# A change to a kernel

A Trainium2 kernel in raw Bass. Each change is traced through the code before it is run; then its result is given, and at the end why.

## The inputs

From the reference program:

~~~python
kernel_name = 'mk_macaron_d1_jaxref_r8_6e67dc'
_drawn_inputs = setup_inputs
def setup_inputs(seed: int=0):
    np.random.seed(seed)
    _w = jnp.asarray
    def _L0_attn_setup():
        import jax, jax.numpy as jnp
        import numpy as np
        import math
        B, S, D_IN, D_KQ, D_OUT = (4, 256, 128, 128, 128)
        key = jax.random.key(seed)
        ks = jax.random.split(key, 7)
        sc = 0.02
        return {'x': jax.random.normal(ks[0], (B, S, D_IN), jnp.float32), 'Wq': jax.random.normal(ks[1], (D_KQ, D_IN), jnp.float32) * sc, 'bq': jax.random.normal(ks[2], (D_KQ,), jnp.float32) * sc, 'Wk': jax.random.normal(ks[3], (D_KQ, D_IN), jnp.float32) * sc, 'bk': jax.random.normal(ks[4], (D_KQ,), jnp.float32) * sc, 'Wv': jax.random.normal(ks[5], (D_OUT, D_IN), jnp.float32) * sc, 'bv': jax.random.normal(ks[6], (D_OUT,), jnp.float32) * sc}
    _L0_attn_in = _L0_attn_setup()
    def _L0_ffn_setup():
        import jax, jax.numpy as jnp
        import numpy as np
        N_HEADS = 4
        key = jax.random.key(seed)
        k1, k2, k3, k4 = jax.random.split(key, 4)
        dmodel, n_experts, expert_size = (128, 64, 128)
        B, S = (4, 256)
        x = jax.random.normal(k1, (B, S, dmodel), dtype=jnp.float32)
        expert_sel = jax.random.normal(k2, (n_experts, dmodel), dtype=jnp.float32) * dmodel ** (-0.5)
        keys = jax.random.normal(k3, (n_experts, dmodel, expert_size), dtype=jnp.float32) * dmodel ** (-0.5)
        values = jax.random.normal(k4, (n_experts, expert_size, dmodel), dtype=jnp.float32) * (n_experts * expert_size) ** (-0.5)
        return {'x': x, 'expert_sel': expert_sel, 'keys': keys, 'values': values}
    _L0_ffn_in = _L0_ffn_setup()
    _d = {'L0_attn_x': _L0_attn_in['x'], 'L0_attn_Wq': _L0_attn_in['Wq'], 'L0_attn_bq': _L0_attn_in['bq'], 'L0_attn_Wk': _L0_attn_in['Wk'], 'L0_attn_bk': _L0_attn_in['bk'], 'L0_attn_Wv': _L0_attn_in['Wv'], 'L0_attn_bv': _L0_attn_in['bv'], 'L0_ffn_expert_sel': _L0_ffn_in['expert_sel'], 'L0_ffn_keys': _L0_ffn_in['keys'], 'L0_ffn_values': _L0_ffn_in['values']}
    _x0 = _d['L0_attn_x']
    _d['L0_attn_x'] = jax.random.normal(jax.random.fold_in(jax.random.key(seed), 1), (4, 1024, 128), dtype=_x0.dtype)
    del _x0
    return _d
def setup_inputs(seed=0):
    import zlib
    import numpy as np
    out = dict(_drawn_inputs(seed))
    spreads = {}
    factors = {'L0_attn_Wq': 8.0, 'L0_attn_bq': 22.081, 'L0_attn_Wk': 8.0, 'L0_attn_bk': 64.0}
    for name, (base, spread) in spreads.items():
        noise = np.random.default_rng([zlib.crc32(name.encode()), seed]).standard_normal(out[name].shape)
        drawn = base * np.exp(spread * noise) if base else spread * noise
        out[name] = jnp.asarray(drawn.astype(out[name].dtype))
    for name, factor in factors.items():
        out[name] = (out[name] * factor).astype(out[name].dtype)
    return out
~~~

## The kernel

This version passes the check below. Parts that the changes do not touch are left out, as marked.

~~~python
import concourse.bass as bass
from concourse import mybir
from contextlib import ExitStack
import math
class SelfSync:
    def __init__(self, eng, sem):
        self.eng, self.sem, self.count, self.loop_part = eng, sem, 0, None
    def did(self, instruction):
        instruction.then_inc(self.sem, 1)
        self.count += 1
    def wait(self):
        self.eng.wait_ge(self.sem, self.count if self.loop_part is None else self.loop_part + self.count)
def moe_attention_macaron_kernel(nc, x, Wq, bq, Wk, bk, Wv, bv, expert_sel, keys, values, out):
    fp32, bf16 = mybir.dt.float32, mybir.dt.bfloat16
    i32, u32 = mybir.dt.int32, mybir.dt.uint32
    ALU, ACT, AX = mybir.AluOpType, mybir.ActivationFunctionType, mybir.AxisListType
    P = 128
    B, S, D = x.shape
    E = keys.shape[0]
    TOP = 4
    NT = B * S // P
    HALVES = 2
    HT = NT // HALVES
    ROUTES = 2 * HALVES
    CH = 4
    RC = HT // CH
    BT = S // P
    BC = BT // CH
    SG = 4
    NG = -(-(HT * TOP + E - 1) // SG)
    SLOTS = NG * SG * P
    UN = 4
    YR = 8
    LAG = UN // 2
    EPS = 1e-5
    SCALE = 1.0 / math.sqrt(D)
    NEVER = -3.0e38
    NONE = -200.0
    LOGIT_CAP = 17.5
    ROUTE_BASE = [0, RC, 2 * RC + 2 * BC, 3 * RC + 4 * BC]
    ATT_BASE = [2 * RC, 3 * RC + 2 * BC]
# ... lines 42 to 44 left out
    with ctx:
        def sb(name, shape, dt=fp32):
            return ctx.enter_context(nc.sbuf_tensor(name, shape, dt))
        def pb(name, shape, dt=fp32):
            return ctx.enter_context(nc.psum_tensor(name, shape, dt))
        def sem(name):
            return ctx.enter_context(nc.semaphore(name))
        Xs = [nc.dram_tensor(f"sorted_in_{h}", [SLOTS, D], fp32).ap() for h in range(HALVES)]
        Ys = [nc.dram_tensor(f"sorted_out_{h}", [SLOTS, D], fp32).ap() for h in range(HALVES)]
        Xs_g = [a.rearrange("(g q p) d -> g p q d", q=SG, p=P) for a in Xs]
        Ys_g = [a.rearrange("(g q p) d -> g p q d", q=SG, p=P) for a in Ys]
        res = sb("res", [P, NT, D])
        xln = sb("xln", [P, NT, D])
# ... lines 58 to 68 left out
        before = sb("before", [P, P], bf16)
# ... lines 70 to 84 left out
        stats = sb("stats", [P, 2, CH, 6])
        msum, mdif, dev2, mean, mdif2, var = (sb(n, [P, 2, CH]) for n in ("msum", "mdif", "dev2", "mean", "mdif2", "var"))
        lnv = sb("lnv", [P, 2, CH])
        shift = sb("shift", [P, 2, CH])
        rstd = sb("rstd", [P, 2, CH])
        nT = sb("nT", [P, 2, CH * P])
        QT = sb("QT", [P, 2, S])
        KT = sb("KT", [P, 2, S])
        V = xin[:, :, :, :].rearrange("p u q d -> p (u q) d").rearrange("p (a b) d -> p a b d", a=2)
        Pm = sb("Pm", [P, 2, S])
        PT = sb("PT", [P, 2, S])
# ... lines 96 to 125 left out
        bank45 = pb("bank45", [P, 2, 512])
        bank67 = pb("bank67", [P, 2, 512])
        def turned_place(r, c):
            if r < HALVES:
                return bank01[:, c % 2, :]
            return bank45[:, 0, :] if c == 2 else bank01[:, 1, :]
        def logits_place(r, c):
            if r < HALVES:
                return bank23[:, c % 2, :]
            return (bank45, bank67)[c % 2][:, 1, :]
# ... lines 136 to 147 left out
        w_ready = sem("w_ready")
        stats_ready = sem("stats_ready")
        ln_ready = sem("ln_ready")
        rstd_ready = sem("rstd_ready")
        shift_ready = sem("shift_ready")
        normed = sem("normed")
        turned = sem("turned")
        nT_ready = sem("nT_ready")
        chunk_mm = sem("chunk_mm")
        logits_out = sem("logits_out")
        top_ready = sem("top_ready")
        gate_exp = sem("gate_exp")
        gates_ready = sem("gates_ready")
# ... lines 161 to 168 left out
        pos_ready = sem("pos_ready")
        scattered = [sem(f"scattered{h}") for h in range(HALVES)]
# ... lines 171 to 189 left out
        z_added = sem("z_added")
        dve_self = sem("dve_self")
        out_stored = sem("out_stored")
        block = ctx.enter_context(nc.Block())
        def tile_of(buf, t):
            return buf[:, bass.ds(t, 1), :].rearrange("p o d -> p (o d)")
        def skewed(eng, r, step, lo=-2):
            for g in range(lo, 0):
                step(g, r * NG + g, g)
            if r == 0:
                for g in range(UN):
                    step(g, g, g)
            first_turn = 1 if r == 0 else 0
            with eng.Fori(first_turn, NG // UN - 1) as i:
                for u in range(UN):
                    step(None, i * UN + (r * NG + u), u)
            for g in range(NG - UN, NG):
                step(g, r * NG + g, g)
        @block.sync
        def _(sp):
            def load_x(c):
                sp.dma_start(res[:, c * CH:(c + 1) * CH, :], x_t[:, c * CH:(c + 1) * CH, :]).then_inc(x_in[c], 16)
            def load_weights():
                for j, w in enumerate((Wq, Wk, Wv)):
                    sp.dma_start(w_in[:, j, :], w).then_inc(w_loaded, 16)
                sp.dma_start(bq_c[:, :], bq.rearrange("(p o) -> p o", o=1)).then_inc(w_loaded, 16)
                sp.dma_start(bk_c[:, :], bk.rearrange("(p o) -> p o", o=1)).then_inc(w_loaded, 16)
                sp.dma_start(bv_r[:, :], bv.rearrange("(o d) -> o d", o=1).to_broadcast([P, D])).then_inc(w_loaded, 16)
# ... lines 218 to 232 left out
            def scatter_done(r):
                sp.wait_ge(scattered[r % HALVES], 16 * TOP * HT * (r // HALVES + 1))
# ... lines 235 to 237 left out
                def load(g, n, s, h=h):
                    if not isinstance(n, int) or n >= UN:
                        sp.wait_ge(slots_turned, n - (UN - 1))
                    sp.dma_start(xin[:, s, :, :], Xs_g[h][bass.ds(g, 1)].rearrange("o p q d -> (o p) q d")
                                 if not isinstance(g, int) else Xs_g[h][g]).then_inc(xin_loaded[s], 16)
                def store(g, n, s):
                    sp.wait_ge(y_ready, n + 1)
                    sp.dma_start(Ys_g[h][bass.ds(g, 1)].rearrange("o p q d -> (o p) q d")
                                 if not isinstance(g, int) else Ys_g[h][g],
                                 yout[:, s, :, :]).then_inc(y_stored[s], 16)
# ... lines 248 to 275 left out
        def _(gp):
# ... lines 277 to 296 left out
            def scatter(r):
# ... lines 298 to 302 left out
                for t in range(h * HT, (h + 1) * HT):
                    if t % CH == 0:
                        gp.wait_ge(pos_ready, r * RC + t % HT // CH + 1)
                    for k in range(TOP):
                        nc.gpsimd.indirect_dma_start(
                            out=Xs[h], out_offset=bass.IndirectOffsetOnAxis(ap=pos[:, t, k:k + 1], axis=0),
                            in_=xln[:, t, :], in_offset=None).then_inc(scattered[h], 16)
            def gather(r):
                h = r % HALVES
# ... lines 312 to 330 left out
        def _(pe):
            def turn_sel():
                pe.wait_ge(sel_loaded, 16)
                nc.tensor.transpose(bank67[:, 0, 0:E], w_in[0:E, 3, :], ident[0:E, 0:E]).then_inc(sel_turned, 1)
            def turn_weights():
                pe.wait_ge(w_loaded, 16 * 6)
                pe.wait_ge(owner_ready, 1)
                for j in range(3):
                    last = nc.tensor.transpose(bank67[:, 0, j * P:(j + 1) * P], w_in[:, j, :], ident[:, :])
                last.then_inc(w_turned, 1)
            def turn_chunk(idx, to, tile0):
                pe.wait_ge(normed, idx + 1)
                if idx >= 2:
                    pe.wait_ge(nT_ready, idx - 1)
                for q in range(CH):
                    last = nc.tensor.transpose(to[:, q * P:(q + 1) * P], xln[:, tile0 + q, :], ident[:, :])
                last.then_inc(turned, 1)
            def route_turn(r, c):
                turn_chunk(ROUTE_BASE[r] + c, turned_place(r, c), (r % HALVES) * HT + c * CH)
            def route_logits(r, c):
                pe.wait_ge(nT_ready, ROUTE_BASE[r] + c + 1)
                if r * RC + c >= 2:
                    pe.wait_ge(logits_out, r * RC + c - 1)
                to = logits_place(r, c)
                for q in range(CH):
                    last = nc.tensor.matmul(to[:, q * E:(q + 1) * E], nT[:, c % 2, q * P:(q + 1) * P],
                                            wT[:, 3, 0:E], start=True, stop=True)
                last.then_inc(chunk_mm, 1)
            def route(r):
                if r >= HALVES:
                    route_turn(r, RC - 1)
                    route_logits(r, RC - 1)
                else:
                    if r == 0:
                        pe.wait_ge(const_ready, 11)
                    for c in range(RC + 1):
                        if c < RC:
                            route_turn(r, c)
                        if r == 0 and c == 0:
                            turn_sel()
                            pe.wait_ge(sel_ready, 1)
                        if c >= 1:
                            route_logits(r, c - 1)
                if r == 1:
                    pe.wait_ge(w_ready, 1)
                pe.wait_ge(runs_ready, r + 1)
                nc.tensor.matmul(bank67[0:E, 0, 0:1], runs[:, :, HT - 1], ones_b[:, 0:1],
                                 start=True, stop=True).then_inc(cnt_mm, 1)
                eh = E // 2
                for j in range(2):
                    nc.tensor.matmul(bank45[:, j, :], before[:, :], mask[:, j * eh:(j + 1) * eh, :].rearrange("p e t -> p (e t)"),
                                     start=True, stop=False)
                    nc.tensor.matmul(bank45[:, j, :], ones_b[:, :], runs[:, j * eh:(j + 1) * eh, :].rearrange("p e t -> p (e t)"),
                                     start=False, stop=False)
                pe.wait_ge(tiles_ready, r + 1)
                nc.tensor.matmul(bank67[0:E, 0, 0:1], upto[:, :], tiles_b[:, :], start=True, stop=True).then_inc(end_mm, 1)
                pe.wait_ge(start_ready, r + 1)
                nc.tensor.matmul(bank67[0:1, 1, 0:NG * SG], ones_b[0:E, 0:1], past[:, :],
                                 start=True, stop=True).then_inc(owner_mm, 1)
                for j in range(2):
                    last = nc.tensor.matmul(bank45[:, j, :].rearrange("p (e t) -> p e t", t=HT), tile_rows[:, :],
                                            start_d[:, j * eh:(j + 1) * eh].unsqueeze(2).to_broadcast([E, eh, HT]),
                                            start=False, stop=True)
                last.then_inc(rank_mm, 1)
            def experts(r):
                h = r % HALVES
                regs = [pe.alloc_register(f"pe_owner{r}_{q}") for q in range(SG)]
                pe.wait_ge(owner_ready, r + 1)
                pe.wait_ge(pos_ready, (r + 1) * RC)
                if r == 0:
                    pe.wait_ge(vals_loaded, 16)
                def turn(n, s, u):
                    pe.wait_ge(xin_loaded[u], u_count(n, u))
                    if not isinstance(n, int) or n >= 2:
                        pe.wait_ge(sxT_ready, n - 1)
                    for q in range(SG):
                        last = nc.tensor.transpose(bank01[:, s, q * P:(q + 1) * P], xin[:, u, q, :], ident[:, :])
                    last.then_inc(slots_turned, 1)
                def u_count(n, u):
                    return (n - u) * (16 // UN) + 16 if not isinstance(n, int) else 16 * (n // UN + 1)
                def first(n, s, u):
                    pe.wait_ge(sxT_ready, n + 1)
                    pe.wait_ge(keys_staged, n + 1)
                    if not isinstance(n, int) or n >= 2:
                        pe.wait_ge(h_ready, n - 1)
                    for q in range(SG):
                        last = nc.tensor.matmul(bank23[:, s, q * P:(q + 1) * P], wk[:, u, q, :],
                                                sxT[:, s, q * P:(q + 1) * P], start=True, stop=True)
                    last.then_inc(h_mm, 1)
                def second(n, s, g):
                    pe.load(regs, owner[0:1, h, bass.ds(g * SG, SG)])
                    pe.wait_ge(h_ready, n + 1)
                    if not isinstance(n, int) or n >= 2:
                        pe.wait_ge(y_ready, n - 1)
                    for q in range(SG):
                        e = pe.snap(regs[q], min_val=0, max_val=E - 1)
                        last = nc.tensor.matmul(bank45[:, s, q * D:(q + 1) * D], hT[:, s, q * P:(q + 1) * P],
                                                vals_sb[:, bass.ds(e, 1), :].rearrange("p o d -> p (o d)"),
                                                start=True, stop=True)
                    last.then_inc(y_mm, 1)
                def step(g, n, u):
                    if g is None or g + 2 < NG:
                        turn(n + 2, u % 2, (u + 2) % UN)
                    if g is None or (g >= -1 and g + 1 < NG):
                        first(n + 1, (u + 1) % 2, (u + 1) % UN)
                    if g is None or g >= 0:
                        second(n, u % 2, n - r * NG)
                skewed(pe, r, step)
            def attend(pair):
                base = ATT_BASE[pair]
                place = ((bank67[:, 1, :], bank23[:, 0, :], bank23[:, 1, :]),
                         (bank45[:, 0, :], bank45[:, 1, :], bank67[:, 0, :]))
                def project(c):
                    n = 2 * BC * pair + c
                    pe.wait_ge(nT_ready, base + c + 1)
                    if c == 0:
                        pe.wait_ge(owner_ready, HALVES + pair)
                    if c == 1:
                        pe.wait_ge(pos_ready, (HALVES + pair) * RC)
                    if c >= 2:
                        pe.wait_ge(q_ready, n - 1)
                        pe.wait_ge(k_ready, n - 1)
                        pe.wait_ge(v_ready, n - 1)
                    to_q, to_k, to_v = place[c % 2]
                    nc.tensor.matmul(to_q, wT[:, 0, :], nT[:, c % 2, :], start=True, stop=True).then_inc(q_mm, 1)
                    nc.tensor.matmul(to_k, wT[:, 1, :], nT[:, c % 2, :], start=True, stop=True).then_inc(k_mm, 1)
                    for q in range(CH):
                        last = nc.tensor.matmul(to_v[:, q * D:(q + 1) * D], nT[:, c % 2, q * P:(q + 1) * P],
                                                wT[:, 2, :], start=True, stop=True)
                    last.then_inc(chunk_mm, 1)
                for c in range(2 * BC + 1):
                    if c < 2 * BC:
# ... lines 463 to 537 left out
        def _(act):
            nc.scalar.preload_act_table_set("natural_log_exp_and_others")
            act.dma_start(w_in[0:E, 3, :], expert_sel).then_inc(sel_loaded, 16)
            act.wait_ge(const_ready, 11)
            def sel_out():
                act.wait_ge(sel_turned, 1)
                nc.scalar.copy(wT[:, 3, 0:E], bank67[:, 0, 0:E]).then_inc(sel_ready, 1)
            def weights_out():
                act.wait_ge(w_loaded, 16 * 6)
                nc.scalar.mul(bq_s[:, :], bq_c[:, :], SCALE)
                act.wait_ge(w_turned, 1)
                nc.scalar.copy(wT[:, 0:3, :], bank67[:, 0, 0:3 * P].rearrange("p (j n) -> p j n", j=3)).then_inc(w_ready, 1)
            def inverse_spread(idx, c):
                act.wait_ge(stats_ready, idx + 1)
                nc.scalar.activation(lnv[:, c, :], var[:, c, :], ACT.Ln, bias=eps_c[:, 0:1]).then_inc(ln_ready, 1)
                act.wait_ge(ln_ready, idx + 1)
                nc.scalar.activation(rstd[:, c, :], lnv[:, c, :], ACT.Exp, scale=-0.5).then_inc(rstd_ready, 1)
            def normalise(idx, c, tile0):
                act.wait_ge(shift_ready, idx + 1)
                for q in range(CH):
                    last = nc.scalar.activation(xln[:, tile0 + q, :], res[:, tile0 + q, :], ACT.Identity,
                                                bias=shift[:, c, q:q + 1], scale=rstd[:, c, q:q + 1])
                last.then_inc(normed, 1)
            def copy_turned(idx, c, place):
                act.wait_ge(turned, idx + 1)
                if idx >= 2:
                    act.wait_ge(chunk_mm, idx - 1)
                nc.scalar.copy(nT[:, c, :], place).then_inc(nT_ready, 1)
            def norm_steps(base, chunks, tile0, after=None, once=None, late=False):
                def turned_out(c):
                    copy_turned(base + c, c % 2, bank01[:, c % 2, :])
                    if after is not None:
                        after(c)
                for c in range(chunks + 2):
                    if late and c >= 2:
                        turned_out(c - 2)
                    if c < chunks:
                        inverse_spread(base + c, c % 2)
                    if 0 <= c - 1 < chunks:
                        normalise(base + c - 1, (c - 1) % 2, tile0 + (c - 1) * CH)
                    if c == 1 and once is not None:
                        once()
                    if not late and c >= 2:
                        turned_out(c - 2)
            def route_part(r, c, part):
                idx = ROUTE_BASE[r] + c
                if part == 0:
                    inverse_spread(idx, c % 2)
                elif part == 1:
                    normalise(idx, c % 2, (r % HALVES) * HT + c * CH)
                else:
                    copy_turned(idx, c % 2, turned_place(r, c))
            def route(r):
                h = r % HALVES
                if r < HALVES:
                    norm_steps(ROUTE_BASE[r], RC, h * HT, once=sel_out if r == 0 else None)
                else:
                    route_part(r, RC - 2, 2)
                    route_part(r, RC - 1, 0)
                    route_part(r, RC - 1, 1)
                    route_part(r, RC - 1, 2)
                act.wait_ge(top_ready, (r + 1) * RC)
                if r >= 1:
                    act.wait_ge(gates_ready, r)
                nc.scalar.activation(ge[:, :, :], top[:, :, 0, :], ACT.Exp, scale=-1.0).then_inc(gate_exp, 1)
            def experts(r):
                def step(g, n, u):
                    if g is None or g + 2 < NG:
                        m = n + 2
                        act.wait_ge(slots_turned, m + 1)
                        if not isinstance(m, int) or m >= 2:
                            act.wait_ge(h_mm, m - 1)
                        nc.scalar.copy(sxT[:, u % 2, :], bank01[:, u % 2, :]).then_inc(sxT_ready, 1)
                    if g is None or (g >= -1 and g + 1 < NG):
                        m = n + 1
                        act.wait_ge(h_mm, m + 1)
                        if not isinstance(m, int) or m >= 2:
                            act.wait_ge(y_mm, m - 1)
                        nc.scalar.activation(hT[:, (u + 1) % 2, :], bank23[:, (u + 1) % 2, :], ACT.Relu).then_inc(h_ready, 1)
                    if g is None or g >= 0:
                        act.wait_ge(y_mm, n + 1)
                        if not isinstance(n, int):
                            act.wait_ge(y_stored[u % 2], n * 8 - 8 * (u % 2))
                        elif n >= 2:
                            act.wait_ge(y_stored[u % 2], 16 * (n // 2))
                        nc.scalar.copy(yout[:, u % 2, :, :].rearrange("p q d -> p (q d)"), bank45[:, u % 2, :]).then_inc(y_ready, 1)
                skewed(act, r, step)
            def attend(pair):
                score_bank = (bank45, bank67)
                place = ((bank67[:, 1, :], bank23[:, 0, :]), (bank45[:, 0, :], bank45[:, 1, :]))
                def project_out(c):
                    n = 2 * BC * pair + c
                    row, half = c // BC, c % BC
                    to_q, to_k = place[c % 2]
                    act.wait_ge(q_mm, n + 1)
                    nc.scalar.activation(QT[:, row, half * 512:(half + 1) * 512], to_q, ACT.Identity,
                                         bias=bq_s[:, 0:1], scale=SCALE).then_inc(q_ready, 1)
                    act.wait_ge(k_mm, n + 1)
                    nc.scalar.activation(KT[:, row, half * 512:(half + 1) * 512], to_k, ACT.Identity,
                                         bias=bk_c[:, 0:1]).then_inc(k_ready, 1)
                act.wait_ge(scattered[pair], 16 * TOP * HT)
                norm_steps(ATT_BASE[pair], 2 * BC, pair * HT, lambda c: project_out(c - 1) if c else None,
                           late=pair == 1)
                project_out(2 * BC - 1)
                def exps(j):
                    z, i = pair * 2 * BT + j, j % BT
                    act.wait_ge(max_ready, z + 1)
                    if z >= 2:
                        act.wait_ge(p_turned, z - 1)
                    if z >= 4:
                        act.wait_ge(z_added, z - 3)
                    w = (i + 1) * P
                    nc.scalar.activation(Pm[:, j % 2, 0:w], score_bank[j % 2][:, :, :].rearrange("p a n -> p (a n)")[:, 0:w],
                                         ACT.Exp, bias=nmax[:, j % 2, :], accum_out=rowsum[:, j % 4, :]).then_inc(exp_ready, 1)
                def probs_out(j):
                    z, i = pair * 2 * BT + j, j % BT
                    act.wait_ge(p_turned, z + 1)
                    if z >= 2:
                        act.wait_ge(z_mm, z - 1)
                    if z == 0:
                        act.wait_ge(filled[HALVES - 1], 16 * (SLOTS * D // (P * zero.shape[1])))
                    w = (i + 1) * P
                    nc.scalar.copy(PT[:, j % 2, 0:w], bank01[:, :, :].rearrange("p a n -> p (a n)")[:, 0:w]).then_inc(pT_ready, 1)
                along = {BT - 3: ((0, 0),), BT - 2: ((0, 1),), BT - 1: ((1, 0),), BT: ((0, 2), (1, 1)),
                         BT + 1: ((1, 2),), BT + 4: ((2, 0),), 2 * BT - 2: ((2, 1),)}
                exps(0)
                exps(1)
                probs_out(0)
                for j in range(2 * BT):
                    if j + 1 < 2 * BT:
                        probs_out(j + 1)
                    if j + 2 < 2 * BT:
                        exps(j + 2)
                    for c, part in along.get(j, ()):
                        route_part(HALVES + pair, c, part)
# ... lines 673 to 681 left out
            experts(2)
            experts(3)
        @block.vector
        def _(dve):
            me = SelfSync(dve, dve_self)
            nc.vector.memset(zero, 0.0).then_inc(zero_ready, 1)
            def spread(idx, c, tile0):
                for q in range(CH):
                    me.did(nc.vector.bn_stats(stats[:, c, q, :], res[:, tile0 + q, :]))
                me.wait()
                even, odd = stats[:, c, :, 1], stats[:, c, :, 4]
                me.did(nc.vector.tensor_tensor(msum[:, c, :], even, odd, ALU.add))
                me.did(nc.vector.tensor_tensor(mdif[:, c, :], even, odd, ALU.subtract))
                me.did(nc.vector.tensor_tensor(dev2[:, c, :], stats[:, c, :, 2], stats[:, c, :, 5], ALU.add))
                me.wait()
                me.did(nc.vector.tensor_scalar(mean[:, c, :], msum[:, c, :], -0.5, None, ALU.mult))
                me.did(nc.vector.scalar_tensor_tensor(mdif2[:, c, :], mdif[:, c, :], 0.25, mdif[:, c, :], ALU.mult, ALU.mult))
                me.wait()
                nc.vector.scalar_tensor_tensor(var[:, c, :], dev2[:, c, :], 1.0 / D, mdif2[:, c, :],
                                               ALU.mult, ALU.add).then_inc(stats_ready, 1)
            def shifts(idx, c):
                dve.wait_ge(rstd_ready, idx + 1)
                nc.vector.tensor_tensor(shift[:, c, :], mean[:, c, :], rstd[:, c, :], ALU.mult).then_inc(shift_ready, 1)
            def take(r, c):
                dve.wait_ge(chunk_mm, ROUTE_BASE[r] + c + 1)
                nc.vector.tensor_scalar(lg[:, c * CH:(c + 1) * CH, 0:E], logits_place(r, c)[:, 0:CH * E].rearrange("p (q e) -> p q e", e=E),
                                        LOGIT_CAP, -100.0, ALU.min, ALU.max).then_inc(logits_out, 1)
            def pick(r, c):
                dve.wait_ge(logits_out, r * RC + c + 1)
                for t in range(c * CH, (c + 1) * CH):
                    last = nc.vector.max(top[:, t, 0:2, :].rearrange("p a k -> p (a k)"), lg[:, t, 0:E])
                last.then_inc(top_ready, 1)
                dve.wait_ge(top_ready, r * RC + c + 1)
                me.did(nc.vector.tensor_copy(chosen[:, :, 0, :], top[:, c * CH:(c + 1) * CH, 0, :]))
                me.wait()
                for q in range(CH):
                    me.did(nc.vector.match_replace(left[:, q, :], chosen[:, q, :, :].rearrange("p a k -> p (a k)"), lg[:, c * CH + q, :], NONE))
            def mark(c):
                ts = slice(c * CH, (c + 1) * CH)
                me.wait()
                me.did(nc.vector.tensor_scalar(mask[:, :, ts], left[:, :, 0:E].rearrange("p q e -> p e q"), NONE, None, ALU.is_equal))
            def attend_spread(pair, c):
                dve.wait_ge(combined, pair * HT + (c + 1) * CH)
                spread(ATT_BASE[pair] + c, c % 2, pair * HT + c * CH)
            def route(r):
                h = r % HALVES
                if r < HALVES:
                    for s in range(RC + 4):
                        if s < RC:
                            dve.wait_ge(x_in[h * RC + s], 16)
                            spread(ROUTE_BASE[r] + s, s % 2, h * HT + s * CH)
                        if 0 <= s - 1 < RC:
# ... lines 734 to 740 left out
                        if s >= 4:
                            take(r, s - 4)
                            pick(r, s - 4)
                            mark(s - 4)
                else:
                    c = RC - 1
                    spread(ROUTE_BASE[r] + c, c % 2, h * HT + c * CH)
                    take(r, c - 1)
                    shifts(ROUTE_BASE[r] + c, c % 2)
                    pick(r, c - 1)
                    mark(c - 1)
                    if r == HALVES:
                        combine_next(YR + 2)
                    take(r, c)
                    pick(r, c)
                    mark(c)
                me.wait()
                nc.vector.tensor_tensor_scan(runs[:, :, :].rearrange("p e t -> p (e t)"), restart[:, :, :].rearrange("p e t -> p (e t)"),
                                             mask[:, :, :].rearrange("p e t -> p (e t)"), 0.0,
                                             ALU.mult, ALU.add).then_inc(runs_ready, 1)
                dve.wait_ge(cnt_mm, r + 1)
                me.did(nc.vector.tensor_scalar(cnt_i[:, :], bank67[0:E, 0, 0:1], float(P - 1), None, ALU.add))
# ... lines 763 to 770 left out
                me.did(nc.vector.tensor_copy(end_c[:, :], bank67[0:E, 0, 0:1]))
                me.wait()
                me.did(nc.vector.tensor_tensor(start_c[:, :], end_c[:, :], tiles_b[:, :], ALU.subtract))
                me.did(nc.vector.tensor_scalar(past[:, :], iota_j[:, :], end_c[:, 0:1], None, ALU.is_ge))
                me.wait()
                nc.vector.tensor_scalar(start_d[:, :], ident[0:E, 0:E], start_c[:, 0:1], None, ALU.mult).then_inc(start_ready, 1)
                dve.wait_ge(owner_mm, r + 1)
                nc.vector.tensor_scalar(owner[0:1, h, :], bank67[0:1, 1, 0:NG * SG], float(E - 1), None, ALU.min).then_inc(owner_ready, 1)
                dve.wait_ge(rank_mm, r + 1)
                for c in range(RC):
                    ts = slice(c * CH, (c + 1) * CH)
                    me.did(nc.vector.scalar_tensor_tensor(prod[:, :, ts], bank45[:, :, :].rearrange("p a (e t) -> p (a e) t", t=HT)[:, :, ts],
                                                          1.0, mask[:, :, ts], ALU.add, ALU.mult))
                    me.wait()
                    for t in range(c * CH, (c + 1) * CH):
                        me.did(nc.vector.max(slot[:, t, :], prod[:, :, t]))
                    me.wait()
                    nc.vector.tensor_scalar(pos[:, h * HT + c * CH:h * HT + (c + 1) * CH, :], slot[:, ts, 0:TOP], 1.0, None,
                                            ALU.subtract).then_inc(pos_ready, 1)
                    if r == HALVES and c == 0:
                        shifts(ATT_BASE[1], 0)
                        attend_spread(1, 1)
                    if r == HALVES and c == 1:
                        shifts(ATT_BASE[1] + 1, 1)
            def gates(r):
                h = r % HALVES
                for t in range(HT):
                    me.did(nc.vector.max_index(topi[:, t, :], top[:, t, 0:2, :].rearrange("p a k -> p (a k)"), lg[:, t, 0:E]))
                me.wait()
                dve.wait_ge(gate_exp, r + 1)
                me.did(nc.vector.tensor_scalar(ge[:, :, :], ge[:, :, :], 1.0, 2.0, ALU.add, ALU.mult))
                full = [P, HT, TOP, TOP]
                me.did(nc.vector.tensor_tensor(above[:, :, :, :], topi[:, :, 0:TOP].unsqueeze(2).to_broadcast(full),
                                               topi[:, :, 0:TOP].unsqueeze(3).to_broadcast(full), ALU.is_gt))
                me.wait()
                me.did(nc.vector.reciprocal(gk[:, :, :], ge[:, :, :]))
                me.did(nc.vector.tensor_reduce(rank[:, :, :], above[:, :, :, :], AX.X, ALU.add))
                me.wait()
                me.did(nc.vector.tensor_tensor(placed[:, :, :, :], rank[:, :, :].unsqueeze(2).to_broadcast(full),
                                               iota_k[:, :].unsqueeze(1).unsqueeze(3).to_broadcast(full), ALU.is_equal))
                me.wait()
                me.did(nc.vector.tensor_tensor(gsel[:, :, :, :], placed[:, :, :, :], gk[:, :, :].unsqueeze(2).to_broadcast(full),
                                               ALU.mult))
                me.wait()
                nc.vector.tensor_reduce(gate[:, h * HT:(h + 1) * HT, :], gsel[:, :, :, :], AX.X, ALU.add).then_inc(gates_ready, 1)
                dve.wait_ge(gates_ready, r + 1)
            def combine(m, tile, s, ring=None):
                if isinstance(m, int):
                    dve.wait_ge(gathered[s], 16 * TOP * (m // 2 + 1))
                    rows = yg[:, m % YR, :, :]
                else:
                    dve.wait_ge(gathered[s], m * (16 * TOP // 2) + (2 - s) * (16 * TOP // 2))
                    rows = yg[:, bass.ds(ring, 1), :, :].rearrange("p o k d -> p (o k) d")
                for k in range(TOP):
                    ins = nc.vector.scalar_tensor_tensor(
                        tile_of(res, tile), rows[:, k, :], gate[:, bass.ds(tile, 1), k:k + 1].rearrange("p o d -> p (o d)"),
                        tile_of(res, tile), ALU.mult, ALU.add)
                    if k < TOP - 1:
                        me.did(ins)
                        me.wait()
                    else:
                        ins.then_inc(combined, 1)
            def combine_two(m):
                for u in (m, m + 1):
                    dve.wait_ge(gathered[u % 2], 16 * TOP * (u // 2 + 1))
                start = me.count
                for k in range(TOP):
                    for u in (m, m + 1):
                        if k:
                            dve.wait_ge(dve_self, start + 2 * k - 1 + u - m)
                        ins = nc.vector.scalar_tensor_tensor(res[:, u, :], yg[:, u % YR, k, :], gate[:, u, k:k + 1],
                                                             res[:, u, :], ALU.mult, ALU.add)
                        if k < TOP - 1:
                            me.did(ins)
                        else:
                            ins.then_inc(combined, 1)
            def experts(r):
                h = r % HALVES
                regs = [dve.alloc_register(f"dve_owner{r}_{q}") for q in range(2 * SG)]
                dve.wait_ge(owner_ready, r + 1)
                if r == 0:
                    dve.wait_ge(keys_loaded, 16)
                def stage(n, s, g):
                    if s % 2 == 0:
                        dve.load(regs, owner[0:1, h, bass.ds(g * SG, 2 * SG)])
                    if not isinstance(n, int) or n >= UN:
                        dve.wait_ge(h_mm, n - (UN - 1))
                    for q in range(SG):
                        e = dve.snap(regs[s % 2 * SG + q], min_val=0, max_val=E - 1)
                        last = nc.vector.tensor_copy(wk[:, s, q, :], keys_sb[:, bass.ds(e, 1), :].rearrange("p o d -> p (o d)"))
                    last.then_inc(keys_staged, 1)
                def step(g, n, u):
                    if g is None or g + 2 < NG:
                        stage(n + 2, (u + 2) % UN, n - r * NG + 2)
                    if h == 1 and u % 2 == 1 and (g is None or g >= 0):
                        tile_after(g, n, u)
                def tile_after(g, n, u):
                    if g is None:
                        t = loop_turn[0] * (UN // 2) + (u // 2 - LAG)
                        combine(t + (r - 1) * HT, t, (u // 2 - LAG) % 2, t % YR)
                    elif g // 2 >= LAG:
                        t = g // 2 - LAG
                        combine((r - 1) * HT + t, t, t % 2)
                loop_turn = [None]
                first_turn = 1 if r == 0 or h == 1 else 0
                for g in range(-2, first_turn * UN):
                    step(g, r * NG + g, g)
                turns = NG // UN - 1 - first_turn
                per_turn = (UN // 2) * (TOP - 1) if h == 1 else 0
                n_before = me.count
                with dve.Fori(first_turn, first_turn + turns) as i:
                    loop_turn[0] = i
                    me.loop_part = i * per_turn - first_turn * per_turn if per_turn else None
                    for u in range(UN):
                        step(None, i * UN + (r * NG + u), u)
                me.loop_part = None
                assert me.count - n_before == per_turn
                me.count += per_turn * (turns - 1)
                for g in range(NG - UN, NG):
                    step(g, r * NG + g, g)
            def attend(pair, between):
                place_v = (bank23[:, 1, :], bank67[:, 0, :])
                def values_out(c):
                    n = 2 * BC * pair + c
                    dve.wait_ge(chunk_mm, ATT_BASE[pair] + c + 1)
                    nc.vector.tensor_tensor(V[:, c // BC, (c % BC) * CH:(c % BC + 1) * CH, :],
                                            place_v[c % 2].rearrange("p (q d) -> p q d", d=D),
                                            bv_r[:, :].unsqueeze(1).to_broadcast([P, CH, D]), ALU.add).then_inc(v_ready, 1)
                if pair == 0:
                    for c in range(2 * BC + 1):
                        if c == 2 * BC - 1:
                            for t in range(HT - LAG, HT, 2):
                                combine_two(t)
                        if c < 2 * BC:
                            attend_spread(pair, c)
                        if c > 0:
                            shifts(ATT_BASE[pair] + c - 1, (c - 1) % 2)
                    values_out(0)
                    values_out(1)
                    between(-2)
# ... lines 911 to 924 left out
                def largest(j):
                    dve.wait_ge(s_mm, pair * 2 * BT + j + 1)
                    src = (bank45, bank67)[j % 2][:, :, :].rearrange("p a n -> p (a n)")
                    nc.vector.tensor_reduce(nmax[:, j % 2, :], src[:, 0:(j % BT + 1) * P], AX.X, ALU.max,
                                            negate=True).then_inc(max_ready, 1)
                r = HALVES + pair
                def alongside(j):
                    def spread_chunk(c):
                        dve.wait_ge(z_added, (pair * RC + c + 1) * CH)
                        spread(ROUTE_BASE[r] + c, c % 2, pair * HT + c * CH)
                    if j == BT - 4:
# ... lines 936 to 949 left out
                        spread_chunk(2)
                    elif j == BT + 4:
                        shifts(ROUTE_BASE[r] + 2, 0)
                    elif j == BT + 5:
                        pick(r, 1)
                        mark(1)
                largest(0)
                largest(1)
                for j in range(2 * BT):
                    z = pair * 2 * BT + j
                    if j + 2 < 2 * BT:
                        largest(j + 2)
                    if j < 2:
# ... lines 963 to 966 left out
                    nc.vector.scalar_tensor_tensor(res[:, z, :], bank23[:, j % 2, 0:D], rinv[:, j % 2, :], res[:, z, :],
                                                   ALU.mult, ALU.add).then_inc(z_added, 1)
                    between(j)
                    alongside(j)
                dve.wait_ge(z_added, 2 * BT * (pair + 1))
            done = [0]
            def combine_next(upto_n):
                while done[0] + 2 <= min(upto_n, HT):
                    combine_two(HT + done[0])
                    done[0] += 2
            route(0)
            gates(0)
            route(1)
            gates(1)
            experts(0)
            experts(1)
            attend(0, lambda j: combine_next(min(4 + j // 3 * 2, YR)))
            route(2)
            attend(1, lambda j: gates(2) if j == BT - 2 else None)
            route(3)
            experts(2)
            gates(3)
            experts(3)
            for t in range(HT - LAG, HT):
                combine(2 * HT + t, t, t % 2)
            for t in range(HT):
                combine(3 * HT + t, HT + t, t % 2)
_INS = ['L0_attn_x', 'L0_attn_Wq', 'L0_attn_bq', 'L0_attn_Wk', 'L0_attn_bk', 'L0_attn_Wv', 'L0_attn_bv',
        'L0_ffn_expert_sel', 'L0_ffn_keys', 'L0_ffn_values']
def kernel(**inputs):
# ... lines 997 to 1002 left out
    for name in _INS:
        a = _np.ascontiguousarray(inputs[name])
        arrays[f"in_{name}_dram"] = a
        args.append(nc.dram_tensor(f"in_{name}_dram", a.shape, _mybir.dt.from_np(a.dtype), kind="ExternalInput").ap())
    shape = inputs['L0_attn_x'].shape
    out = nc.dram_tensor("out_0_dram", shape, _mybir.dt.float32, kind="ExternalOutput").ap()
# ... lines 1009 to 1012 left out
~~~

## The check

Each version is built for the chip and then run in the instruction-level simulator with its race detector on. The run must end, and the outputs must be finite and agree with the reference within bounds. A version can fail by a data race, a semaphore race, a deadlock, NaN or inf, wrong values, a read of memory that it has not written, or a refusal by the build. The simulator fills memory that was never written with NaN and refuses most reads of bytes that still belong to an earlier tile.

## Change 1, to the kernel above

~~~diff
--- before.py
+++ after.py
@@ -151,6 +151,7 @@
         rstd_ready = sem("rstd_ready")
         shift_ready = sem("shift_ready")
         normed = sem("normed")
+        normed_too = sem("normed_too")
         turned = sem("turned")
         nT_ready = sem("nT_ready")
         chunk_mm = sem("chunk_mm")
@@ -340,6 +341,9 @@
                 last.then_inc(w_turned, 1)
             def turn_chunk(idx, to, tile0):
                 pe.wait_ge(normed, idx + 1)
+                for r in range(HALVES, ROUTES):
+                    if idx == ROUTE_BASE[r] + RC - 1:
+                        pe.wait_ge(normed_too, r - HALVES + 1)
                 if idx >= 2:
                     pe.wait_ge(nT_ready, idx - 1)
                 for q in range(CH):
@@ -396,7 +400,6 @@
                 h = r % HALVES
                 regs = [pe.alloc_register(f"pe_owner{r}_{q}") for q in range(SG)]
                 pe.wait_ge(owner_ready, r + 1)
-                pe.wait_ge(pos_ready, (r + 1) * RC)
                 if r == 0:
                     pe.wait_ge(vals_loaded, 16)
                 def turn(n, s, u):
@@ -433,6 +436,8 @@
                         turn(n + 2, u % 2, (u + 2) % UN)
                     if g is None or (g >= -1 and g + 1 < NG):
                         first(n + 1, (u + 1) % 2, (u + 1) % UN)
+                    if g == -1 and h == 0:
+                        pe.wait_ge(pos_ready, (r + HALVES) * RC)
                     if g is None or g >= 0:
                         second(n, u % 2, n - r * NG)
                 skewed(pe, r, step)
@@ -552,9 +557,9 @@
                 nc.scalar.activation(lnv[:, c, :], var[:, c, :], ACT.Ln, bias=eps_c[:, 0:1]).then_inc(ln_ready, 1)
                 act.wait_ge(ln_ready, idx + 1)
                 nc.scalar.activation(rstd[:, c, :], lnv[:, c, :], ACT.Exp, scale=-0.5).then_inc(rstd_ready, 1)
-            def normalise(idx, c, tile0):
+            def normalise(idx, c, tile0, rows=CH):
                 act.wait_ge(shift_ready, idx + 1)
-                for q in range(CH):
+                for q in range(rows):
                     last = nc.scalar.activation(xln[:, tile0 + q, :], res[:, tile0 + q, :], ACT.Identity,
                                                 bias=shift[:, c, q:q + 1], scale=rstd[:, c, q:q + 1])
                 last.then_inc(normed, 1)
@@ -563,7 +568,7 @@
                 if idx >= 2:
                     act.wait_ge(chunk_mm, idx - 1)
                 nc.scalar.copy(nT[:, c, :], place).then_inc(nT_ready, 1)
-            def norm_steps(base, chunks, tile0, after=None, once=None, late=False):
+            def norm_steps(base, chunks, tile0, after=None, once=None, late=False, ahead=False):
                 def turned_out(c):
                     copy_turned(base + c, c % 2, bank01[:, c % 2, :])
                     if after is not None:
@@ -571,9 +576,9 @@
                 for c in range(chunks + 2):
                     if late and c >= 2:
                         turned_out(c - 2)
-                    if c < chunks:
+                    if c < chunks and (c > 0 or not ahead):
                         inverse_spread(base + c, c % 2)
-                    if 0 <= c - 1 < chunks:
+                    if 0 <= c - 1 < chunks and (c > 1 or not ahead):
                         normalise(base + c - 1, (c - 1) % 2, tile0 + (c - 1) * CH)
                     if c == 1 and once is not None:
                         once()
@@ -584,7 +589,7 @@
                 if part == 0:
                     inverse_spread(idx, c % 2)
                 elif part == 1:
-                    normalise(idx, c % 2, (r % HALVES) * HT + c * CH)
+                    normalise(idx, c % 2, (r % HALVES) * HT + c * CH, CH // 2 if c == RC - 1 else CH)
                 else:
                     copy_turned(idx, c % 2, turned_place(r, c))
             def route(r):
@@ -621,6 +626,10 @@
                         elif n >= 2:
                             act.wait_ge(y_stored[u % 2], 16 * (n // 2))
                         nc.scalar.copy(yout[:, u % 2, :, :].rearrange("p q d -> p (q d)"), bank45[:, u % 2, :]).then_inc(y_ready, 1)
+                    if r == 1 and g == NG - 2:
+                        inverse_spread(ATT_BASE[0], 0)
+                        act.wait_ge(scattered[0], 16 * TOP * HT)
+                        normalise(ATT_BASE[0], 0, 0)
                 skewed(act, r, step)
             def attend(pair):
                 score_bank = (bank45, bank67)
@@ -635,9 +644,10 @@
                     act.wait_ge(k_mm, n + 1)
                     nc.scalar.activation(KT[:, row, half * 512:(half + 1) * 512], to_k, ACT.Identity,
                                          bias=bk_c[:, 0:1]).then_inc(k_ready, 1)
-                act.wait_ge(scattered[pair], 16 * TOP * HT)
+                if pair == 1:
+                    act.wait_ge(scattered[1], 16 * TOP * HT)
                 norm_steps(ATT_BASE[pair], 2 * BC, pair * HT, lambda c: project_out(c - 1) if c else None,
-                           late=pair == 1)
+                           late=pair == 1, ahead=pair == 0)
                 project_out(2 * BC - 1)
                 def exps(j):
                     z, i = pair * 2 * BT + j, j % BT
@@ -685,9 +695,8 @@
         def _(dve):
             me = SelfSync(dve, dve_self)
             nc.vector.memset(zero, 0.0).then_inc(zero_ready, 1)
-            def spread(idx, c, tile0):
-                for q in range(CH):
-                    me.did(nc.vector.bn_stats(stats[:, c, q, :], res[:, tile0 + q, :]))
+            def spread(idx, c, tile0, first=0):
+                spread_rows(c, tile0, range(first, CH))
                 me.wait()
                 even, odd = stats[:, c, :, 1], stats[:, c, :, 4]
                 me.did(nc.vector.tensor_tensor(msum[:, c, :], even, odd, ALU.add))
@@ -699,6 +708,9 @@
                 me.wait()
                 nc.vector.scalar_tensor_tensor(var[:, c, :], dev2[:, c, :], 1.0 / D, mdif2[:, c, :],
                                                ALU.mult, ALU.add).then_inc(stats_ready, 1)
+            def spread_rows(c, tile0, rows):
+                for q in rows:
+                    me.did(nc.vector.bn_stats(stats[:, c, q, :], res[:, tile0 + q, :]))
             def shifts(idx, c):
                 dve.wait_ge(rstd_ready, idx + 1)
                 nc.vector.tensor_tensor(shift[:, c, :], mean[:, c, :], rstd[:, c, :], ALU.mult).then_inc(shift_ready, 1)
@@ -744,9 +756,14 @@
                             mark(s - 4)
                 else:
                     c = RC - 1
-                    spread(ROUTE_BASE[r] + c, c % 2, h * HT + c * CH)
+                    spread(ROUTE_BASE[r] + c, c % 2, h * HT + c * CH, first=CH - 1)
                     take(r, c - 1)
                     shifts(ROUTE_BASE[r] + c, c % 2)
+                    dve.wait_ge(shift_ready, ROUTE_BASE[r] + c + 1)
+                    for q in range(CH // 2, CH):
+                        last = nc.vector.tensor_scalar(xln[:, h * HT + c * CH + q, :], res[:, h * HT + c * CH + q, :],
+                                                       rstd[:, c % 2, q:q + 1], shift[:, c % 2, q:q + 1], ALU.mult, ALU.add)
+                    last.then_inc(normed_too, 1)
                     pick(r, c - 1)
                     mark(c - 1)
                     if r == HALVES:
@@ -774,6 +791,8 @@
                 me.did(nc.vector.tensor_scalar(past[:, :], iota_j[:, :], end_c[:, 0:1], None, ALU.is_ge))
                 me.wait()
                 nc.vector.tensor_scalar(start_d[:, :], ident[0:E, 0:E], start_c[:, 0:1], None, ALU.mult).then_inc(start_ready, 1)
+                if r == HALVES:
+                    shifts(ATT_BASE[1], 0)
                 dve.wait_ge(owner_mm, r + 1)
                 nc.vector.tensor_scalar(owner[0:1, h, :], bank67[0:1, 1, 0:NG * SG], float(E - 1), None, ALU.min).then_inc(owner_ready, 1)
                 dve.wait_ge(rank_mm, r + 1)
@@ -788,7 +807,6 @@
                     nc.vector.tensor_scalar(pos[:, h * HT + c * CH:h * HT + (c + 1) * CH, :], slot[:, ts, 0:TOP], 1.0, None,
                                             ALU.subtract).then_inc(pos_ready, 1)
                     if r == HALVES and c == 0:
-                        shifts(ATT_BASE[1], 0)
                         attend_spread(1, 1)
                     if r == HALVES and c == 1:
                         shifts(ATT_BASE[1] + 1, 1)
@@ -844,9 +862,10 @@
                             me.did(ins)
                         else:
                             ins.then_inc(combined, 1)
-            def experts(r):
+            owner_regs = [[dve.alloc_register(f"dve_owner{r}_{q}") for q in range(2 * SG)] for r in range(ROUTES)]
+            def experts(r, begin=True, rest=True):
                 h = r % HALVES
-                regs = [dve.alloc_register(f"dve_owner{r}_{q}") for q in range(2 * SG)]
+                regs = owner_regs[r]
                 dve.wait_ge(owner_ready, r + 1)
                 if r == 0:
                     dve.wait_ge(keys_loaded, 16)
@@ -871,9 +890,14 @@
                     elif g // 2 >= LAG:
                         t = g // 2 - LAG
                         combine((r - 1) * HT + t, t, t % 2)
+                if begin:
+                    step(-2, r * NG - 2, -2)
+                    step(-1, r * NG - 1, -1)
+                if not rest:
+                    return
                 loop_turn = [None]
                 first_turn = 1 if r == 0 or h == 1 else 0
-                for g in range(-2, first_turn * UN):
+                for g in range(first_turn * UN):
                     step(g, r * NG + g, g)
                 turns = NG // UN - 1 - first_turn
                 per_turn = (UN // 2) * (TOP - 1) if h == 1 else 0
@@ -888,6 +912,8 @@
                 me.count += per_turn * (turns - 1)
                 for g in range(NG - UN, NG):
                     step(g, r * NG + g, g)
+                    if r == 1 and g == NG - 2:
+                        attend_spread(0, 0)
             def attend(pair, between):
                 place_v = (bank23[:, 1, :], bank67[:, 0, :])
                 def values_out(c):
@@ -901,7 +927,7 @@
                         if c == 2 * BC - 1:
                             for t in range(HT - LAG, HT, 2):
                                 combine_two(t)
-                        if c < 2 * BC:
+                        if 0 < c < 2 * BC:
                             attend_spread(pair, c)
                         if c > 0:
                             shifts(ATT_BASE[pair] + c - 1, (c - 1) % 2)
@@ -953,6 +979,9 @@
                     elif j == BT + 5:
                         pick(r, 1)
                         mark(1)
+                    elif j == 2 * BT - 2:
+                        dve.wait_ge(z_added, (pair + 1) * HT - 1)
+                        spread_rows((RC - 1) % 2, (pair + 1) * HT - CH, range(CH - 1))
                 largest(0)
                 largest(1)
                 for j in range(2 * BT):
@@ -982,9 +1011,9 @@
             experts(1)
             attend(0, lambda j: combine_next(min(4 + j // 3 * 2, YR)))
             route(2)
-            attend(1, lambda j: gates(2) if j == BT - 2 else None)
+            attend(1, lambda j: gates(2) if j == BT - 2 else experts(2, rest=False) if j == 2 * BT - 3 else None)
             route(3)
-            experts(2)
+            experts(2, begin=False)
             gates(3)
             experts(3)
             for t in range(HT - LAG, HT):
~~~

### Trace

1. The diff in order. Sizes: HT=16, RC=4, BT=8, BC=2, NG=32, UN=4, ROUTE_BASE=[0,4,12,20], ATT_BASE=[8,16].
 - New semaphore `normed_too`; `turn_chunk` waits for it at idx 15 and 23.
 - PE `experts` drops `pos_ready >= (r+1)*RC` and gets `(r+HALVES)*RC` at g=-1 when h==0 (banks 01, 23, 45).
 - ACT `normalise` takes `rows`; part 1 of chunk 3 does two rows.
 - `norm_steps` takes `ahead`; idx 8's steps move into ACT `experts(1)` at g=30, with the `scattered[0]` wait.
 - DVE `spread` splits into `spread_rows` plus the rest (`stats`).
 - DVE `route` for r>=2 writes two rows of `xln`.
 - `shifts(ATT_BASE[1], 0)` moves to just before the `owner_mm` wait.
 - DVE `experts` gets `begin`/`rest`, with registers allocated up front.
 - `attend_spread(0, 0)` moves into DVE `experts(1)` at g=30.
 - `alongside` j=14 runs three `bn_stats` early; `experts(2, rest=False)` runs at j=13 of `attend(1)`.

2. `normed_too`. For r=2, 12+3=15 waits for 1; for r=3, 20+3=23 waits for 2. Attention indices 8..11 and 16..19 match neither. DVE increments once per `route(2)` and `route(3)`, on the second of two in-order instructions. ACT still increments `normed` once per chunk, so its count stays idx+1. All four rows are therefore ready before the transposes.

3. Do the two DVE rows have the right value and a legal form? ACT computes `res*rstd + shift`; DVE does `mult` by `rstd`, then `add` of `shift`. Both scalars are fp32 [P,1] operands, and the Trainium skill's VectorE page requires the same dtype for two such scalars, which holds. The skill also warns that a same-engine read after write can be stale. Here `dve.wait_ge(shift_ready, ROUTE_BASE[r] + c + 1)` covers `shift`, `shifts` waited on `rstd_ready`, and `dve.wait_ge(z_added, 2 * BT * (pair + 1))` covers `res`. The operands are sound.

4. Can that write overtake an old reader of `xln` tiles 14, 15 (or 30, 31)? The readers are the scatter DMA of route r-2 and the PE transposes of that route and of attention. ACT waited for all 1024 of `scattered[h]` before its own attention writes. Those lead through `normed`, `turned`, `nT_ready` and `chunk_mm` to DVE's `values_out`. Old reads are ordered. The new scatter waits on `pos_ready`, which follows PE's `normed_too` wait through `turned`, the logits and `take`. Both directions close.

5. Cycle between ACT and DVE in route(2)? DVE: `spread` gives `stats_ready` 16, `take(r, 2)` needs idx 14's logits, `shifts` needs `rstd_ready` 16. ACT: copies idx 14, then parts 0 and 1. ACT's copy needs nothing later from DVE, so `take` is fed, and `rstd` follows `stats_ready`. No cycle.

6. Early statistics. At j=14, z=14 within the pair, `z_added >= (pair+1)*16-1` is 15 for pair 0, met by the add just issued. Rows 0..2 are tiles 12..14; `spread(..., first=CH-1)` does tile 15 after the final `z_added` wait. `spread`'s `me.wait()` uses the full count, so it covers all four. Slot is (RC-1)%2=1. Chunk 2 uses slot 0 (its visible `shifts(..., 0)` is at j=12), and nothing printed uses slot 1 at j=14 or 15. Part of `alongside` is left out, but its printed later branches are j=12 and 13, distinct from 14.

7. ACT and DVE around g=30 of `experts(1)`. Could ACT stop there for ever? ACT issues Ln for idx 8 once `stats_ready` is 9. DVE at g=30 has combined tiles 0..12 (g=29 gives t=14-2=12), so `combined >= 4` holds and `attend_spread(0, 0)` runs. ACT then waits for `shift_ready` 9. DVE goes on: g=31 combines tile 13, then `attend(0)` c=1 runs `attend_spread(0, 1)` (`combined >= 8`), then `shifts(8)` on `rstd_ready` 9. None of these needs ACT's last copy at g=31: tile 13 is gathered from half 0, whose output route 0 made. PE may pause meanwhile. The wait ends.

8. Does `ahead` repeat or drop anything? c=0 skips the inverse; c=1 does inverse 9 and skips normalise 8; c=2 does inverse 10, normalise 9, copy 8. Order remains 8, 9, 10, 11. Slot 0 of `shift` is rewritten for idx 10 only after `rstd_ready` 11, which ACT reaches after normalise 8; ScalarE's queue is strict FIFO by the Trainium skill's PSUM page. `mean[:, 0]` is rewritten after `shifts(8)`. `me.loop_part` is None at g=30, and the loop's count assertion has already run. Consistent.

9. `shifts(16)` before `owner_mm`: does `rstd_ready` 17 arrive? It needs `stats_ready` 17 from `attend_spread(1, 0)`. That call is not printed; no printed line between the new and old place contains it, so it can lie only in unshown lines. `combine_next(10)` gives 26 combined, enough for 20. ACT needs `top_ready` 12 and `gates_ready` 2, both already issued by DVE, and `scattered[1]` from route 1. No visible dependence on `owner_ready` from route 2 stands in ACT's way.

10. PE without the entry wait: which reads of banks 01, 23 and 45 did `pos_ready` guard? Before g=0, `turn` writes bank01 and `first` writes bank23. Bank01's route copies are closed by `nT_ready` in `route_logits`. Bank23's logits (r=0) and attention sums (r=2) are read by DVE before `start_ready` of the following route, which PE awaited in its own route. DVE's remaining read, `prod`, is of bank45, first written by `second` at g=0. At g=-1, r=0 waits for 8 and r=2 for 16, all positions of both halves; r=1 and r=3 inherit that. The values are reachable: DVE finishes route(1) before `experts(0)` and route(3) before the rest of `experts(2)`.

11. Early `experts(2)` staging. It loads `owner[0]` after `owner_ready` 3; route(3) writes `owner[1]`. Groups 64 and 65 write `wk` slots 0 and 1 after `h_mm` 61 and 62, so their old users, groups 60 and 61, are finished. Registers 0..3 and 4..7 are used at once; g=0 reloads them for slot 2. `begin=False` starts at g=0, so `keys_staged` is counted once per group. Each route owns its registers, and the number allocated is unchanged. Could `wk` share bytes with route(3)'s scratch? The allocation lines are left out, and no printed view shows such sharing; only `V` over `xin` is visible.

12. Weighing. The riskiest new access is DVE's write of `xln` alongside ACT; the `normed_too` wait and the attention chain close it. The moved bank45 guard closes with `pe.wait_ge(pos_ready, (r + HALVES) * RC)`. What remains is unseen aliasing and the unseen `attend_spread(1, 0)`. The forecast is a pass.

Verdict before the run: it passes the check (chance of passing: 80 in 100).

### Result

The version passed the check.

## Why change 1 passed

A near version failed with a data race:

~~~text
PsumBankConflict: PSUM bank conflict (core 0): PE WRITE(bank45) and the earlier DVE READ(bank45) both use PSUM bank 4, partitions 0-31, and nothing orders them: the earlier instruction is DVE instruction #1141 and engine PE is only synchronized with DVE instructions through #1121.
[cut]
~~~

From that version to this one:

~~~diff
--- before.py
+++ after.py
@@ -424,6 +424,4 @@
                     pe.load(regs, owner[0:1, h, bass.ds(g * SG, SG)])
                     pe.wait_ge(h_ready, n + 1)
-                    if isinstance(n, int) and n == r * NG and h == 0:
-                        pe.wait_ge(pos_ready, (r + HALVES) * RC)
                     if not isinstance(n, int) or n >= 2:
                         pe.wait_ge(y_ready, n - 1)
@@ -439,4 +437,6 @@
                     if g is None or (g >= -1 and g + 1 < NG):
                         first(n + 1, (u + 1) % 2, (u + 1) % UN)
+                    if g == -1 and h == 0:
+                        pe.wait_ge(pos_ready, (r + HALVES) * RC)
                     if g is None or g >= 0:
                         second(n, u % 2, n - r * NG)
~~~

The easiest place to break is the moved bank45 guard. `second` writes bank45, which DVE reads for `prod` before each `pos_ready` increment. The entry wait `pe.wait_ge(pos_ready, (r + 1) * RC)` is gone.

Now `if g == -1 and h == 0` emits `pe.wait_ge(pos_ready, (r + HALVES) * RC)`, which is 8 for r=0 and 16 for r=2. `skewed` runs `for g in range(lo, 0)` in Python for every route, so g=-1 is always an integer there, ahead of the first `second`. Routes 1 and 3 follow on the same queue, and 8 and 16 already cover both halves.

The near version put the wait in `second` under `isinstance(n, int) and n == r * NG and h == 0`. Only r=0 has integer steps for g=0..3. For r=2, `first_turn` is 0, so g=0 lies inside `eng.Fori` and n is an expression; the wait is never emitted. PE's first bank45 writes in `experts(2)` then lack an order after the reads in `route(3)`.

The message reports that kind of pair: PE WRITE(bank45) against DVE READ(bank45), with PE synchronized only through #1121 and not #1141. That #1141 is a `prod` read of `route(3)` is likely; the message does not name it. The emission rule comes from the code. The PSUM skill page says that two engines on one bank and quadrant at the same time collide; a chip was not run.

The trace in hindsight. The forecast was right. Step 10 decided it: it named `prod` as DVE's remaining bank45 read and `second` as the first writer, and put the waits at 8 and 16. It did not remark that g=0 of route 2 is a loop step, which is why placing the wait at g=-1 matters; the near version turns on that. Step 12 ranked the `xln` write as riskier.



Steps 6, 9 and 11 rested partly on left-out lines: the other `alongside` branches, the place of `attend_spread(1, 0)`, and the allocation of `wk`. The pass settles those doubts for the simulator run only.

To carry over. When a wait is emitted under a Python test on a step number, check for every call of the step helper whether that number is a Python integer or a loop expression, since the wait may silently vanish for some routes. Here, for a moved PSUM guard, find each route's first write and confirm that the wait is emitted ahead of it.
